# A change to a kernel

A Trainium2 kernel in raw Bass. Each change is traced through the code before it is run; then its result is given, and at the end why.

## The inputs

The reference program's inputs, by name, type and shape:

~~~text
L0_attn_x: float32 [8, 256, 128]
L0_attn_wq: float32 [1024, 128]
L0_attn_w_kv_down: float32 [64, 128]
L0_attn_w_k_up: float32 [1024, 64]
L0_attn_w_v_up: float32 [1024, 64]
L0_attn_wo: float32 [128, 1024]
L0_ffn_gate_w: float32 [128, 8]
L0_ffn_gate_b: float32 [8]
L0_ffn_w1: float32 [8, 128, 512]
L0_ffn_b1: float32 [8, 512]
L0_ffn_w2: float32 [8, 512, 128]
L0_ffn_b2: float32 [8, 128]
~~~

## The kernel

This version passes the check below. Parts that the changes do not touch are left out, as marked.

~~~python
from contextlib import ExitStack
import numpy as np
import concourse.bass as bass
from concourse import mybir
F32 = mybir.dt.float32
F32R = mybir.dt.float32r
BF16 = mybir.dt.bfloat16
I32 = mybir.dt.int32
U32 = mybir.dt.uint32
ALU = mybir.AluOpType
ACT = mybir.ActivationFunctionType
X_AXIS = mybir.AxisListType.X
P = 128
B, S, C = 8, 256, 128
NT = B * S // P
H, HD = 16, 64
HALF = HD // 2
LAT = 64
NG = 4
HPG = H // NG
NP = H // 2
NI = 2 * NG
E, FF = 8, 512
FB = FF // P
TOP_K = 2
NR = NT + E - 2
FW = FF + FB
LN_EPS = 1e-5
NEG = -1e30
SW = P + S
NQ = 4
TQ = NT // NQ
QW = TQ * P
DW = LAT + E
LEAD = 5
G_LEAD = LEAD * NP
TURNS = ((0, 2), (2, 4), (4, 8), (8, 12), (12, 16))
W_PARTS = NG
TWO_J = 20
COUNT_SLOT = 18
SCATTER_SLOT = 22
GATHER_SLOT = G_LEAD + 3
GATHER_ORDER = (10, 11, 0, 1, 2, 3, 12, 13, 4, 5, 6, 7, 8, 9, 14, 15)
FINALS = {48: 0, 50: 5, 52: 1, 54: 2, 56: 3, 58: 6, 60: 4}
FINAL_ORDER = tuple(FINALS.values()) + (7,)
Z_PART = 18
def host_constants():
    f = np.float32
    inv = (f(1.0) / f(10000.0) ** (np.arange(0, HD, 2, dtype=f) / f(HD))).astype(f)
    ang = np.arange(S, dtype=f)[None, :] * np.tile(inv, HPG)[:, None]
# ... lines 51 to 63 left out
def wait(eng, s, v):
    if not isinstance(v, int) or v > 0:
        eng.wait_ge(s, v)
def build(nc, x, wqT, w_dgT, w_kupT, w_vup, woT, gate_b, w1, b1, w2, b2,
          c_rot, c_ident, c_mask, c_before, c_expert, c_excl, c_incl, c_tile, out):
    with ExitStack() as ctx:
        def sb(name, shape, dt=F32):
            return ctx.enter_context(nc.sbuf_tensor(name, shape, dt))
        def sem(name):
            return ctx.enter_context(nc.semaphore(name))
        bank = [ctx.enter_context(nc.psum_tensor(f"bank{i}", [P, 512], F32)) for i in range(8)]
        s_bank, t_bank, j_bank, w_bank, o_bank, y_bank = bank[0:2], bank[2:4], bank[4], bank[5], bank[6], bank[7]
        sorted_x = nc.dram_tensor("sorted_x", [NR * P, C], F32).ap()
        sorted_g = nc.dram_tensor("sorted_g", [NR * P, C], F32).ap()
        ident = sb("ident", [P, P])
        eye2 = sb("eye2", [P, LAT], F32R)
        mask = sb("mask", [P, SW])
        x_sb = sb("x_sb", [P, NT, C])
# ... lines 82 to 106 left out
        pexp = sb("pexp", [P, 2, 2, SW])
        probs = sb("probs", [P, 2, 2, SW])
        probsT = sb("probsT", [P, 2, 2, SW])
        ctxT = sb("ctxT", [P, NP, S])
        y_keep = sb("y_keep", [P, LEAD, 2 * C])
        gated = sb("gated", [P, 2 * C])
        res = sb("res", [P, 2 * C])
        wdg = sb("wdg", [C, DW])
        wdg_h = sb("wdg_h", [C, DW], F32R)
        wdg_l = sb("wdg_l", [C, DW], F32R)
        z = sb("z", [P, NR, C])
        wv_sb = z[:, 0:4, :].rearrange("p n c -> p (n c)").rearrange("p (n l) -> p n l", l=LAT)
        wo_sb = z[:, 4:12, :]
# ... lines 120 to 151 left out
        wkup = w1_sb[:, H * HD:2 * H * HD]
# ... lines 153 to 155 left out
        NC_IN = 5
# ... lines 157 to 159 left out
        wk_in = [sem(f"wk_in{i}") for i in range(2)]
# ... lines 161 to 165 left out
        m_in = sem("m_in")
# ... lines 167 to 184 left out
        vo_done = sem("vo_done")
# ... lines 186 to 196 left out
        tile_ready = sem("tile_ready")
# ... lines 198 to 209 left out
        probsT_ready = sem("probsT_ready")
        pv_done = sem("pv_done")
        ctx_ready = sem("ctx_ready")
        y_step = sem("y_step")
        y_read = sem("y_read")
        res_ready = sem("res_ready")
        out_done = sem("out_done")
        xs_in = sem("xs_in")
        xsT_done = sem("xsT_done")
        xsT_ready = sem("xsT_ready")
        h_done = sem("h_done")
        hid_ready = sem("hid_ready")
        w1_ready = sem("w1_ready")
# ... lines 223 to 228 left out
        w_part = [slice(i * S, (i + 1) * S) for i in range(W_PARTS)]
        def program(start, slot, finish, experts):
            start()
            for g in range(B * NP):
                if g == G_LEAD:
                    finish(LEAD - 1)
                    experts()
                slot(g)
            finish(B - 1)
        def scaler(g, i, k):
            busy = SCATTER_SLOT <= g - 1 < SCATTER_SLOT + NT or GATHER_SLOT <= g - 1 < GATHER_SLOT + NT
            return "pool" if k or not busy else ("vector", "scalar")[i]
        def take_turns(eng, g, i, k):
            if g and scaler(g - 1, i, k) != scaler(g, i, k):
                eng.wait_ge(probs_ready[i][k], g)
        def turned_to(u):
            t0, t1 = TURNS[u]
            return (bank[0], o_bank, w_bank, w_bank, w_bank)[u][:, 0:(t1 - t0) * P]
        def latents_to(u):
            t0, t1 = TURNS[u]
            return (bank[1], bank[0], w_bank, w_bank, w_bank)[u][0:DW, 0:(t1 - t0) * P]
        def tokens(u):
            return slice(TURNS[u][0] * P, TURNS[u][1] * P)
        def logits_at(u):
            return slice(0, QW) if u > 1 else tokens(u)
        def over_tiles(eng, step):
            step(-1, 1)
            step(0, 0)
            step(1, 1)
            with eng.Fori(1, NR // 2 - 1) as m:
                step(2 * m, 0)
                step(2 * m + 1, 1)
            step(NR - 2, 0)
            step(NR - 1, 1)
        def experts_of(engine, first, count):
            return nc.values_load_multi_w_load_instructions(
                tile_e[0:1, bass.ds(first, count)], engines=[engine], min_val=0, max_val=E - 1)[1]
        def has(t, lead):
            return not isinstance(t, int) or 0 <= t + lead < NR
        def bank_of(m):
            return bank[4 + m % 2] if m < NI or m - NI >= TWO_J else j_bank
        half_rows = [slice(HD * i, HD * i + HD) for i in range(2)]
        block = ctx.enter_context(nc.Block())
        def place_halves(eng, n, halves):
            for half in halves:
                for pair in range(2):
                    eng.dma_start(qk_sb[half::2, :, 2 * (n % NG) + pair, :],
                                  staged[HD * pair:HD * pair + HD, n % 2, half]).then_inc(qk_in[n % NG], 16)
        @block.sync
        def _(sp):
            def place(n, halves=(0, 1)):
                sp.wait_ge(staged_ready, 2 * n + 2)
                wait(sp, scores_done, 2 * n + 2 - NP)
                place_halves(sp, n, halves)
            def start():
                xv = x.rearrange("b (n p) c -> p (b n) c", p=P)
                def rows_in(u):
                    n = slice(*TURNS[u])
                    sp.dma_start(x_sb[:, n, :], xv[:, n, :]).then_inc(x_in[u], 16)
                rows_in(0)
                sp.dma_start(wq_in[:, 0:S], wqT[:, 0:S]).then_inc(wq_in_done[0], 16)
                sp.dma_start(rot[:], c_rot).then_inc(rot_in, 16)
                rows_in(1)
                sp.dma_start(wq_in[:, S:], wqT[:, S:]).then_inc(wq_in_done[1], 16)
                sp.dma_start(wv_sb, w_vup).then_inc(w_in, 16)
                sp.dma_start(wo_sb, woT).then_inc(w_in, 16)
                sp.dma_start(mask[:, 0:P], c_mask).then_inc(m_in, 16)
                sp.dma_start(mask[:, 2 * P:3 * P], c_mask).then_inc(m_in, 16)
                sp.dma_start(gb[:], gate_b.rearrange("(a e) -> a e", a=1).broadcast_to([P, E])).then_inc(gb_in, 16)
                rows_in(2)
                place(0, (0,))
                place(1)
                rows_in(3)
                place(2)
                rows_in(4)
                place(3)
                for dst, src in ((cex[:], c_expert), (cexcl[:], c_excl), (cincl[:], c_incl),
                                 (cbef, c_before), (ctile[:], c_tile[0:1])):
                    sp.dma_start(dst, src).then_inc(c_in, 16)
            def expert_weights(k):
                if k == 0:
                    sp.wait_ge(wq_low, W_PARTS)
                    sp.wait_ge(wk_low, W_PARTS)
                    w1_view = w1_sb[:].rearrange("p (e f) -> p e f", e=E)
                    sp.dma_start(w1_view[:, :, 0:FF], w1.rearrange("e c f -> c e f")).then_inc(f_in, 16)
                    sp.dma_start(w1_view[:, :, FF:FW], b1).then_inc(f_in, 16)
                elif k == 1:
                    for i in range(FB):
                        sp.dma_start(w2_sb[:, i], w2.rearrange("e (k p) c -> k p e c", p=P)[i]).then_inc(f_in, 16)
                else:
                    sp.dma_start(b2_all[:], b2.rearrange("e c -> (e c)").rearrange("(a n) -> a n", a=1)
                                 .broadcast_to([P, E * C])).then_inc(fb_in, 16)
                    sp.wait_ge(zero_ready, 1)
                    sp.dma_start(sorted_x.rearrange("(j p) c -> p j c", p=P),
                                 zeros.unsqueeze(1).broadcast_to([P, NR, C])).then_inc(zero_out, 16)
            def store(k):
                b = FINAL_ORDER[k]
                sp.wait_ge(res_ready, k + 1)
                sp.dma_start(out[b].rearrange("(n p) c -> p n c", p=P),
                             res[:].rearrange("p (n c) -> p n c", c=C)).then_inc(out_done, 16)
            def load(first, last):
                sp.dma_start(z[:, first:last, :],
                             sorted_x.rearrange("(j p) c -> p j c", p=P)[:, first:last, :]).then_inc(xs_in, 16)
            def slot(g):
                if g in FINALS:
                    store(FINAL_ORDER.index(FINALS[g]))
                if g == G_LEAD - 1:
                    sp.wait_ge(scattered, 16 * NT)
                    load(0, 4)
                    sp.wait_ge(xs_in, 16)
                    load(4, NR)
                if g % 2 and g + NI < B * NP:
                    place((g + NI) // 2)
                if g in (1, 3, 5):
                    expert_weights(g // 2)
            def finish(b):
                if b == B - 1:
                    store(B - 1)
            def experts():
                for q, n in enumerate((slice(0, Z_PART), slice(Z_PART, NR))):
                    sp.wait_ge(g_ready, q + 1)
                    sp.dma_start(sorted_g.rearrange("(j p) c -> p j c", p=P)[:, n, :], z[:, n, :]).then_inc(g_out, 16)
            program(start, slot, finish, experts)
            sp.wait_ge(out_done, 16 * B)
        @block.gpsimd
        def _(pool):
            def rotated(m):
                n = m // 2
                pool.wait_ge(rope_done, m + 1)
                if n >= 2:
                    pool.wait_ge(qk_in[(n - 2) % NG], 64 * ((n - 2) // NG + 1))
                pool.tensor_tensor(staged[:, n % 2, :, m % 2, :], rot_out[:, m % 2, :, 0:S], rot_out[:, m % 2, :, S:2 * S],
                                   op=ALU.add).then_inc(staged_ready, 1)
            def scale(g):
                for i in range(2):
                    for k, c in enumerate(rows):
                        if scaler(g, i, k) == "pool":
                            take_turns(pool, g, i, k)
                            pool.wait_ge(rden_ready, g + 1)
                            wait(pool, probsT_done, 2 * g - 3 + i)
                            pool.tensor_scalar(probs[:, g % 2, i, c], pexp[:, g % 2, i, c], rden[:, g % 2, i, k:k + 1],
                                               1.0, ALU.mult, ALU.mult).then_inc(probs_ready[i][k], 1)
            def scatter(n):
                if n == 0:
                    pool.wait_ge(zero_out, 16)
                    pool.wait_ge(pos_ready, 1)
                pool.indirect_dma_start(
                    out=sorted_x, out_offset=bass.IndirectOffsetOnAxis(ap=pos[:, n:n + 1], axis=0),
                    in_=xn[:, n, :], in_offset=None).then_inc(scattered, 16)
            def gather(n):
                pool.wait_ge(scattered, 16 * NT)
                pool.wait_ge(g_out, 32)
                pool.indirect_dma_start(
                    out=gate[:, n, :], out_offset=None, in_=sorted_g,
                    in_offset=bass.IndirectOffsetOnAxis(ap=pos[:, n:n + 1], axis=0)).then_inc(g_in[n // 2], 16)
            def rstd(u):
                n = slice(*TURNS[u])
                pool.wait_ge(var_ready, u + 1)
                pool.tensor_tensor(rstd_all[:, n], veps[:, n], halfneg[:, n], op=ALU.pow).then_inc(rstd_ready, 1)
            def key_low(i):
                c = w_part[i]
                pool.wait_ge(wk_high, i + 1)
                pool.tensor_tensor(wk_l[:, c], wkup[:, c], wk_h[:, c].bitcast(F32), op=ALU.subtract).then_inc(wk_low, 1)
            def start():
                pool.memset(halfneg[:], -0.5)
                pool.memset(zeros, 0.0).then_inc(zero_ready, 1)
                pool.memset(mask[:, P:2 * P], 0.0).then_inc(zero_ready, 1)
                pool.wait_ge(zero_ready, 2)
                rstd(0)
                key_low(0)
                rstd(1)
                key_low(1)
                key_low(2)
                rotated(0)
                rotated(1)
                key_low(3)
                for m in range(2, 7):
                    rotated(m)
                scale(0)
                rotated(7)
            def slot(g):
                if g + 1 < B * NP and g != G_LEAD:
                    scale(g + 1)
                if SCATTER_SLOT <= g < SCATTER_SLOT + NT:
                    scatter(g - SCATTER_SLOT)
                if GATHER_SLOT <= g < GATHER_SLOT + NT:
                    gather(GATHER_ORDER[g - GATHER_SLOT])
                if g + NI < B * NP:
                    rotated(g + NI)
                if g in (1, 5, 9):
                    rstd(2 + g // 4)
            def finish(b):
                if b == LEAD - 1:
                    scale(G_LEAD + 1)
            def experts():
                ids = [None] * 2
                def own_weights(t, i):
                    wait(pool, h_done, t - 1)
                    wait(pool, hid_ready, t - 1)
                    pool.tensor_copy(w1_own[:, i, :], w1_sb[:, bass.ds(ids[i] * FW, FW)]).then_inc(w1_ready, 1)
                def step(t, i):
                    if has(t, 2):
                        if i == 0:
                            ids[:] = experts_of(mybir.EngineType.Pool, t + 2, 2)
                        own_weights(t + 2, i)
                pool.wait_ge(tile_ready, 1)
                pool.wait_ge(f_in, 16 * (2 + FB))
                ids[:] = experts_of(mybir.EngineType.Pool, 0, 2)
                own_weights(0, 0)
                own_weights(1, 1)
                step(0, 0)
                step(1, 1)
                with pool.Fori(1, NR // 2 - 1) as m:
                    step(2 * m, 0)
                    step(2 * m + 1, 1)
            program(start, slot, finish, experts)
        @block.vector
        def _(dve):
            step = [0]
            def then(ins):
                step[0] += 1
                ins.then_inc(dve_step, 1)
                dve.wait_ge(dve_step, step[0])
            def rotate(m):
                dve.wait_ge(proj_done, m + 1)
                wait(dve, staged_ready, m - 1)
                dve.tensor_tensor(rot_out[:, m % 2], bank_of(m)[:].unsqueeze(1).broadcast_to([P, 2, 2 * S]), rot[:],
                                  op=ALU.mult).then_inc(rope_done, 1)
            def row_max(g):
                dve.wait_ge(scores_done, g + 1)
                wait(dve, exp_done, 2 * g - 2)
                for i in range(2):
                    for k, c in enumerate(rows):
                        t = dve.tensor_tensor_reduce(masked[:, g % 2, i, c], s_bank[i][:, c], mask[:, c], -1.0, -NEG * 1e8,
                                                     ALU.add, ALU.min, negmax[:, g % 2, i, k:k + 1])
                    t.then_inc(masked_ready, 1)
            def denominators(g):
                dve.wait_ge(exp_done, 2 * g + 2)
                dve.reciprocal(rden[:, g % 2].rearrange("p i k -> p (i k)"),
                               rowsum[:, g % 2].rearrange("p i k -> p (i k)")).then_inc(rden_ready, 1)
            def scale(g):
                for i in range(2):
                    for k, c in enumerate(rows):
                        if scaler(g, i, k) == "vector":
                            take_turns(dve, g, i, k)
                            dve.wait_ge(rden_ready, g + 1)
                            wait(dve, probsT_done, 2 * g - 3 + i)
                            dve.tensor_scalar(probs[:, g % 2, i, c], pexp[:, g % 2, i, c], rden[:, g % 2, i, k:k + 1],
                                              None, ALU.mult).then_inc(probs_ready[i][k], 1)
            def stats(u, first=0, last=TQ):
                tiles = range(*TURNS[u])[first:last]
                dve.wait_ge(x_in[u], 16)
                for n in tiles:
                    m = dve.bn_stats(st6[:, n, :], x_sb[:, n, :])
                then(m)
                for n in tiles:
                    m = dve.bn_aggr(mv[:, n, :], st6[:, n, :])
                then(m)
            def variances(u):
                n = slice(*TURNS[u])
                dve.tensor_scalar(veps[:, n], mv[:, n, 1], LN_EPS, None, ALU.add).then_inc(var_ready, 1)
            def normalise(u):
                dve.wait_ge(rstd_ready, u + 1)
                for n in range(*TURNS[u]):
                    dve.tensor_scalar(xn[:, n, :], x_sb[:, n, :], mv[:, n, 0:1], rstd_all[:, n:n + 1],
                                      ALU.subtract, ALU.mult).then_inc(xn_ready, 1)
            def turned_low(u):
                dve.wait_ge(xT_high, u + 1)
                c = tokens(u)
                dve.tensor_tensor(xnT_l[:, c], turned_to(u), xnT_h[:, c].bitcast(F32), op=ALU.subtract).then_inc(xT_low, 1)
            def latents_low(u):
                dve.wait_ge(latT_high, u + 1)
                c = tokens(u)
                dve.tensor_tensor(latT[LAT:P, c], latents_to(u)[0:LAT, :], latT[0:LAT, c].bitcast(F32),
                                  op=ALU.subtract).then_inc(latT_low, 1)
# ... lines 504 to 511 left out
            def best(q):
                dve.wait_ge(lg_ready, q + 1)
                for k in range(q * TQ, (q + 1) * TQ):
                    last = dve.max(top[:, k, :], lg[:, k, :])
                then(last)
            def best_at(q):
                for k in range(q * TQ, (q + 1) * TQ):
                    last = dve.max_index(topi[:, k, :], top[:, k, :], lg[:, k, :])
                then(last)
# ... lines 521 to 539 left out
            def places():
                then(dve.tensor_tensor(rank[:], rank[:], hot[:], op=ALU.mult))
                then(dve.tensor_reduce(place_f[:], rank[:], X_AXIS, ALU.add))
                dve.tensor_copy(pos[:], place_f[:]).then_inc(pos_ready, 1)
            def tile_experts():
                then(dve.tensor_tensor(cmp[:], cum[0:1, 1, :].unsqueeze(1).broadcast_to([1, NR, E]), ctile[:], op=ALU.is_le))
                then(dve.tensor_reduce(tef[:], cmp[:], X_AXIS, ALU.add))
                dve.tensor_scalar(tile_e[:], tef[:], float(E - 1), None, ALU.min).then_inc(tile_ready, 1)
            def weight_low(s_high, v, lo, hi, whole, k, s_low):
                dve.wait_ge(s_high, v)
                dve.scalar_tensor_tensor(out=lo, in0=whole, scalar=k, in1=hi.bitcast(F32), op0=ALU.mult,
                                         op1=ALU.subtract).then_inc(s_low, 1)
            def query_low(i):
                c = w_part[i]
                weight_low(wq_high, i + 1, wq_l[:, c], wq_h[:, c], wq_in[:, c], HD ** -0.5, wq_low)
            def start():
                dve.memset(ones16[:], 1.0).then_inc(hot_ready, 1)
                stats(0)
                variances(0)
                weight_low(wd_high, 1, wdg_l[:], wdg_h[:], wdg[:], 1.0, wd_low)
                stats(1)
                variances(1)
                normalise(0)
                query_low(0)
                turned_low(0)
                latents_low(0)
                dve.wait_ge(rot_in, 16)
                rotate(0)
                rotate(1)
                normalise(1)
                query_low(1)
                turned_low(1)
                rotate(2)
                query_low(2)
                latents_low(1)
                rotate(3)
                query_low(3)
                rotate(4)
                rotate(5)
                dve.wait_ge(m_in, 32)
                dve.wait_ge(zero_ready, 2)
                row_max(0)
                rotate(6)
                row_max(1)
                denominators(0)
                rotate(7)
                logits(0)
            def take_y(b):
                dve.wait_ge(y_step, NP * b + NP)
                dve.tensor_copy(y_keep[:, b, :], y_bank[:, 0:2 * C]).then_inc(y_read, 1)
            def finalise(b):
                k = FINAL_ORDER.index(b)
                dve.wait_ge(g_in[b], 32)
                g2 = gate[:, 2 * b:2 * b + 2, :].rearrange("p n c -> p (n c)")
                if b >= LEAD:
                    dve.wait_ge(y_step, NP * b + NP)
                    m = dve.tensor_tensor(gated[:], y_bank[:, 0:2 * C], g2, op=ALU.mult)
                    m.then_inc(y_read, 1)
                    dve.wait_ge(y_read, b + 1)
                else:
                    then(dve.tensor_tensor(gated[:], y_keep[:, b, :], g2, op=ALU.mult))
                wait(dve, out_done, 16 * k)
                dve.tensor_tensor(res[:], gated[:], x_sb[:, 2 * b:2 * b + 2, :].rearrange("p n c -> p (n c)"),
                                  op=ALU.add).then_inc(res_ready, 1)
            def slot(g):
                if g % NP == 2 and 0 < g // NP < LEAD:
                    take_y(g // NP - 1)
                if g in FINALS and FINALS[g] >= LEAD:
                    finalise(FINALS[g])
# ... lines 609 to 613 left out
                    logits(g // 4)
                if g + 2 < B * NP:
                    row_max(g + 2)
                if g + 1 < B * NP and g != G_LEAD:
                    denominators(g + 1)
                    scale(g + 1)
                if g + NI < B * NP:
                    rotate(g + NI)
                if g == 0:
                    stats(2, 0, 2)
                if g == 1:
                    stats(2, 2, 4)
                    variances(2)
                if g == 2:
# ... lines 628 to 661 left out
                if g == COUNT_SLOT + 3:
                    places()
                if g == COUNT_SLOT + 4:
                    tile_experts()
                if g in FINALS and FINALS[g] < LEAD:
                    finalise(FINALS[g])
            def finish(b):
                if b == B - 1:
                    finalise(b)
                else:
                    denominators(G_LEAD + 1)
                    scale(G_LEAD + 1)
            def experts():
                def turned_rows(t, i):
                    dve.wait_ge(xsT_done, t + 1)
                    wait(dve, h_done, t - 1)
                    dve.tensor_copy(xsT[:, i, :], bank[i][:, 0:P]).then_inc(xsT_ready, 1)
                ids = [None] * 2
                dve.wait_ge(tile_ready, 1)
                dve.wait_ge(fb_in, 16)
                def step_of(t, i):
                    if has(t, 2):
                        turned_rows(t + 2, i)
                    if has(t, 0) and i == 0:
                        ids[:] = experts_of(mybir.EngineType.DVE, t, 2)
                    if has(t, 0):
                        dve.wait_ge(e_done, t + 1)
                        dve.tensor_tensor(z[:, bass.ds(t, 1), :].rearrange("p a c -> p (a c)"), bank[6 + i][:, 0:C],
                                          b2_all[:, bass.ds(ids[i] * C, C)], op=ALU.add).then_inc(z_ready, 1)
                turned_rows(0, 0)
                take_y(LEAD - 1)
                over_tiles(dve, step_of)
            program(start, slot, finish, experts)
        @block.scalar
        def _(act):
            def exponentials(g, i):
                act.wait_ge(masked_ready, 2 * g + i + 1)
                for k, c in enumerate(rows):
                    wait(act, probs_ready[i][k], g - 1)
                    e = act.activation(pexp[:, g % 2, i, c], masked[:, g % 2, i, c], ACT.Exp,
                                       bias=negmax[:, g % 2, i, k:k + 1], scale=-1.0,
                                       accum_out=rowsum[:, g % 2, i, k:k + 1])
                e.then_inc(exp_done, 1)
            def scale(g):
                for i in range(2):
                    for k, c in enumerate(rows):
                        if scaler(g, i, k) == "scalar":
                            take_turns(act, g, i, k)
                            act.wait_ge(rden_ready, g + 1)
                            wait(act, probsT_done, 2 * g - 3 + i)
                            act.mul(probs[:, g % 2, i, c], pexp[:, g % 2, i, c],
                                    rden[:, g % 2, i, k:k + 1]).then_inc(probs_ready[i][k], 1)
            def turned_probs(g):
                wait(act, pv_done, g - 1)
                for i in range(2):
                    act.wait_ge(probsT_done, 2 * g + i + 1)
                    act.copy(probsT[:, g % 2, i, :], t_bank[i][:, 0:SW]).then_inc(probsT_ready, 1)
            def ctx_out(g):
                act.wait_ge(pv_done, g + 1)
                wait(act, y_step, g + 1 - NP)
                act.copy(ctxT[:, g % NP, :], o_bank[:, 0:S]).then_inc(ctx_ready, 1)
            def turned(u):
                act.wait_ge(xT_done, u + 1)
                act.copy(xnT_h[:, tokens(u)], turned_to(u)).then_inc(xT_high, 1)
            def latents_high(u):
                act.wait_ge(latT_done, u + 1)
                act.copy(latT[0:LAT, tokens(u)], latents_to(u)[0:LAT, :]).then_inc(latT_high, 1)
            def logits_out(u):
                act.wait_ge(latT_done, u + 1)
                wait(act, lat_turned, u - 1)
                act.copy(lgT[LAT:DW, logits_at(u)], latents_to(u)[LAT:DW, :]).then_inc(lgT_ready, 1)
            def latents_copied(q):
                src = y_bank if q == 0 else w_bank
                act.wait_ge(lat_turned, q + 1)
                act.copy(lat_all[:, q * TQ:(q + 1) * TQ, :].rearrange("p n l -> p (n l)"),
                         src[:, 0:TQ * LAT]).then_inc(lat_copied, 1)
            def query_high(i):
                c = w_part[i]
                act.wait_ge(wq_in_done[min(i, 1)], 16)
                act.mul(wq_h[:, c], wq_in[:, c], HD ** -0.5).then_inc(wq_high, 1)
            def key_high(i):
                c = w_part[i]
                act.wait_ge(wk_in[min(i, 1)], 16)
                act.copy(wk_h[:, c], wkup[:, c]).then_inc(wk_high, 1)
            def start():
                act.dma_start(wdg[:], w_dgT).then_inc(wd_in, 16)
                act.dma_start(ident[:], c_ident).then_inc(id_in, 16)
                act.dma_start(wkup[:, 0:S], w_kupT[:, 0:S]).then_inc(wk_in[0], 16)
                act.dma_start(wkup[:, S:], w_kupT[:, S:]).then_inc(wk_in[1], 16)
                act.wait_ge(wd_in, 16)
                act.copy(wdg_h[:], wdg[:]).then_inc(wd_high, 1)
                query_high(0)
                key_high(0)
                act.wait_ge(id_in, 16)
                act.copy(eye2[0:LAT, :], ident[0:LAT, 0:LAT])
                act.copy(eye2[LAT:P, :], ident[LAT:P, LAT:P]).then_inc(eye_ready, 1)
                turned(0)
                latents_high(0)
                query_high(1)
                key_high(1)
                query_high(2)
                key_high(2)
                act.wait_ge(staged_ready, 2)
                place_halves(act, 0, (1,))
                turned(1)
                query_high(3)
                key_high(3)
                latents_high(1)
                logits_out(0)
                logits_out(1)
                act.wait_ge(vo_done, 1)
                for i in range(2):
                    act.copy(vo_sb[:, 4 * i:4 * i + 4, :].rearrange("p n c -> p (n c)"), bank[2 + i][:]).then_inc(vo_ready, 1)
                latents_copied(0)
                exponentials(0, 0)
                exponentials(0, 1)
            def slot(g):
                if g in (4, 8, 12):
                    turned(g // 4 + 1)
                if g in (5, 9, 13):
                    latents_high(g // 4 + 1)
                if g in (7, 11, 15):
                    latents_copied(g // 4)
                if g == COUNT_SLOT + 1:
                    act.wait_ge(cnt_done, 1)
                    act.copy(counts[:], w_bank[:, 0:(NT + 1) * E]).then_inc(cnt_read, 1)
                more = g + 1 < B * NP and g != G_LEAD
                if more:
                    exponentials(g + 1, 0)
                if g > 1 and g not in (G_LEAD, G_LEAD + 1):
                    ctx_out(g - 2)
                if more:
                    exponentials(g + 1, 1)
                turned_probs(g)
                if more:
                    scale(g + 1)
                if g in (5, 9, 13):
                    logits_out(g // 4 + 1)
            def finish(b):
                g = NP * b + NP
                ctx_out(g - 2)
                if g == G_LEAD:
                    exponentials(g + 1, 0)
                ctx_out(g - 1)
                if g == G_LEAD:
                    exponentials(g + 1, 1)
                    scale(g + 1)
            def experts():
                def step(t, i):
                    if has(t, 1):
                        act.wait_ge(h_done, t + 2)
                        wait(act, e_done, t)
                        o = 1 - i
                        for k in range(FB):
                            a = act.activation(hidT[:, o, k, :], bank[4 + o][:, k * P:(k + 1) * P], ACT.Gelu,
                                               bias=w1_own[:, o, FF + k:FF + k + 1])
                        a.then_inc(hid_ready, 1)
                over_tiles(act, step)
                for n in (slice(0, Z_PART), slice(Z_PART, NR)):
                    act.wait_ge(z_ready, n.stop)
                    act.activation(z[:, n, :], z[:, n, :], ACT.Silu, scale=float(TOP_K)).then_inc(g_ready, 1)
            program(start, slot, finish, experts)
        @block.tensor
        def _(pe):
# ... lines 826 to 830 left out
            def project(m):
                b, n, g = m // NI, m % NI, m - NI
                wait(pe, rope_done, m if 0 <= g <= TWO_J else m - 1)
                if g == TWO_J + 1:
                    pe.wait_ge(cnt_read, 1)
                for half in range(2):
                    c = slice((2 * (n // 2) + half) * P, (2 * (n // 2) + half + 1) * P)
                    o, t = bank_of(m)[:, half * S:(half + 1) * S], slice(b * S, (b + 1) * S)
                    if n % 2 == 0:
                        last = split_matmul(o, (wq_h[:, c], wq_l[:, c]), (xnT_h[:, t], xnT_l[:, t]))
                    else:
                        pe.matmul(o, wk_h[:, c], latT[:, t], start=True, stop=False)
                        last = pe.matmul(o, wk_l[:, c], latT[:, t], start=False, stop=True)
                last.then_inc(proj_done, 1)
            def scores(g):
                p = g % NP
                if p % 2 == 0:
                    pe.wait_ge(qk_in[p // 2], 64 * (g // NP) + 64)
                wait(pe, masked_ready, 2 * g)
                for i, r in enumerate(half_rows):
                    pe.matmul(s_bank[i][:, P:SW], qk_sb[r, 0, p, P:S], qk_sb[r, 1, p, :], start=True, stop=True)
                for i, r in enumerate(half_rows):
                    m = pe.matmul(s_bank[i][:, 0:P], qk_sb[r, 0, p, 0:P], qk_sb[r, 1, p, 0:P], start=True, stop=True)
                m.then_inc(scores_done, 1)
            def turn(g):
                for i in range(2):
                    wait(pe, probsT_ready, 2 * g + i - 1)
                    for k in range(3):
                        if k < 2:
                            pe.wait_ge(probs_ready[i][k], g + 1)
                        t = pe.transpose(t_bank[i][:, k * P:(k + 1) * P], probs[:, g % 2, i, k * P:(k + 1) * P], ident[:])
                    t.then_inc(probsT_done, 1)
            def values(g):
                b = g // NP
                if g == G_LEAD:
                    pe.wait_ge(z_ready, NR)
                wait(pe, ctx_ready, g)
                pe.wait_ge(probsT_ready, 2 * g + 2)
                for i, r in enumerate(half_rows):
                    pe.matmul(o_bank[r, 0:S], lat_all[:, 2 * b, :], probsT[:, g % 2, i, 0:S], start=True, stop=False)
                for i, r in enumerate(half_rows):
                    m = pe.matmul(o_bank[r, P:S], lat_all[:, 2 * b + 1, :], probsT[:, g % 2, i, S:SW], start=False, stop=True)
                m.then_inc(pv_done, 1)
            def output(g):
                b, p = g // NP, g % NP
                if p == 0:
                    wait(pe, y_read, b)
                if g == 0:
                    pe.wait_ge(lg_ready, 1)
                pe.wait_ge(ctx_ready, g + 1)
                for i in range(2):
                    m = pe.matmul(y_bank[:, i * C:(i + 1) * C], ctxT[:, p, i * P:(i + 1) * P], vo_sb[:, p, :],
                                  start=(p == 0 and i == 0), stop=(p == NP - 1), skip_group_check=True)
                m.then_inc(y_step, 1)
            def turn_rows(u):
                if u == 2:
                    pe.wait_ge(rope_done, NI)
                elif u > 2:
                    pe.wait_ge(lat_copied, u - 1)
                    pe.wait_ge(lg_ready, u - 1)
                for k, n in enumerate(range(*TURNS[u])):
                    pe.wait_ge(xn_ready, n + 1)
                    t = pe.transpose(turned_to(u)[:, k * P:(k + 1) * P], xn[:, n, :], ident[:])
                t.then_inc(xT_done, 1)
            def latents(u):
                if u == 0:
                    pe.wait_ge(wd_low, 1)
                pe.wait_ge(xT_low, u + 1)
                c = tokens(u)
                split_matmul(latents_to(u), (wdg_h[:], wdg_l[:]), (xnT_h[:, c], xnT_l[:, c])).then_inc(latT_done, 1)
            def turn_latents(q):
                pe.wait_ge(latT_low, q + 2)
                pe.wait_ge(lgT_ready, q + 2)
                if q == 0:
                    pe.wait_ge(eye_ready, 1)
                o = y_bank if q == 0 else w_bank
                for n in range(TQ):
                    k = (TQ * q + n) * P
                    pe.matmul(o[:, n * LAT:(n + 1) * LAT], latT[:, k:k + P], eye2[:], start=True, stop=True)
                for n in range(TQ):
                    m = pe.transpose(o[:, TQ * LAT + n * E:TQ * LAT + (n + 1) * E], lgT[LAT:DW, n * P:(n + 1) * P],
                                     ident[LAT:DW, LAT:DW])
                m.then_inc(lat_turned, 1)
# ... lines 914 to 921 left out
                              hot16[:, n:n + 1, :].broadcast_to([P, NT - 1 - n, E]),
                              start=False, stop=(n == NT - 2), skip_group_check=True)
                for n in range(NT):
                    m = pe.matmul(w_bank[:, NT * E:(NT + 1) * E], ones16[:], hot16[:, n, :], start=False, stop=(n == NT - 1),
                                  skip_group_check=True)
                m.then_inc(cnt_done, 1)
            def value_output_weights():
                pe.wait_ge(w_in, 32)
                for h in range(H):
                    r = slice(HD * (h % 2), HD * (h % 2) + HD)
                    m = pe.matmul(bank[2 + h // 8][r, (h // 2 % 4) * C:(h // 2 % 4 + 1) * C], wv_sb[r, h // 2, :],
                                  wo_sb[r, h // 2, :], start=True, stop=True)
                m.then_inc(vo_done, 1)
            def start():
                pe.wait_ge(id_in, 16)
                turn_rows(0)
                latents(0)
                pe.wait_ge(wq_low, 1)
                project(0)
                pe.wait_ge(wk_low, 1)
                pe.wait_ge(latT_low, 1)
                project(1)
                turn_rows(1)
                pe.wait_ge(wq_low, 2)
                project(2)
                latents(1)
                pe.wait_ge(wk_low, 2)
                project(3)
                value_output_weights()
                pe.wait_ge(wq_low, 3)
                project(4)
                turn_latents(0)
                pe.wait_ge(wk_low, 3)
                project(5)
                scores(0)
                pe.wait_ge(wq_low, 4)
                project(6)
                scores(1)
                pe.wait_ge(wk_low, 4)
                project(7)
                pe.wait_ge(vo_ready, 2)
                pe.wait_ge(lat_copied, 1)
            def slot(g):
                if g + 2 < B * NP:
                    scores(g + 2)
                if g + NI < B * NP:
                    project(g + NI)
                turn(g)
                if g in (3, 7, 11):
                    turn_rows(g // 4 + 2)
                if g in (4, 8, 12):
                    latents(g // 4 + 1)
                if g in (6, 10, 14):
                    turn_latents(g // 4)
                if g == COUNT_SLOT:
                    count_tokens()
                if g > 1 and g not in (G_LEAD, G_LEAD + 1):
                    output(g - 2)
                if g > 0 and g != G_LEAD:
                    values(g - 1)
            def turn_tile(t, i):
                wait(pe, xsT_ready, t - 1)
                pe.transpose(bank[i][:, 0:P], z[:, t, :], ident[:]).then_inc(xsT_done, 1)
            def finish(b):
                g = NP * b + NP
                output(g - 2)
                values(g - 1)
                if g == G_LEAD:
                    pe.wait_ge(masked_ready, 2 * G_LEAD + 4)
                    pe.wait_ge(xs_in, 16)
                    turn_tile(0, 0)
                output(g - 1)
            def experts():
                pe.wait_ge(tile_ready, 1)
                pe.wait_ge(f_in, 16 * (2 + FB))
                pe.wait_ge(rope_done, NI * (LEAD + 1))
                ids = [None] * 2
                def step(t, i):
                    o = 1 - i
                    if has(t, 1):
                        pe.wait_ge(xsT_ready, t + 2)
                        pe.wait_ge(w1_ready, t + 2)
                        wait(pe, hid_ready, t)
                        for k in range(FB):
                            m = pe.matmul(bank[4 + o][:, k * P:(k + 1) * P], w1_own[:, o, k * P:(k + 1) * P], xsT[:, o, :],
                                          start=True, stop=True)
                        m.then_inc(h_done, 1)
                    if has(t, 2):
                        turn_tile(t + 2, i)
                    if has(t, 0) and i == 0:
                        ids[:] = experts_of(mybir.EngineType.PE, t, 2)
                    if has(t, 0):
                        e = ids[i]
                        pe.wait_ge(hid_ready, t + 1)
                        if t == 1:
                            pe.wait_ge(xs_in, 32)
                            pe.wait_ge(y_read, LEAD)
                        wait(pe, z_ready, t - 1)
                        for k in range(FB):
                            m = pe.matmul(bank[6 + i][:, 0:C], hidT[:, i, k, :],
                                          w2_sb[:, k, :, :].rearrange("p e c -> p (e c)")[:, bass.ds(e * C, C)],
                                          start=(k == 0), stop=(k == FB - 1))
                        m.then_inc(e_done, 1)
                for t in range(-1, NR):
                    step(t, t % 2)
            program(start, slot, finish, experts)
def kernel(**inputs):
# ... lines 1029 to 1032 left out
    arrays = {
# ... lines 1034 to 1036 left out
        "w_kupT": np.tile(by_half(g["L0_attn_w_k_up"]), (2, 1)),
# ... lines 1038 to 1048 left out
    aps = {k: nc.dram_tensor(f"in_{k}", v.shape, mybir.dt.from_np(v.dtype), kind="ExternalInput").ap()
           for k, v in arrays.items()}
    out = nc.dram_tensor("out", (B, S, C), F32, kind="ExternalOutput").ap()
# ... lines 1052 to 1055 left out
~~~

## The check

Each version is built for the chip and then run in the instruction-level simulator with its race detector on. The run must end, and the outputs must be finite and agree with the reference within bounds. A version can fail by a data race, a semaphore race, a deadlock, NaN or inf, wrong values, a read of memory that it has not written, or a refusal by the build. The simulator fills memory that was never written with NaN and refuses most reads of bytes that still belong to an earlier tile. The race detector takes semaphore waits and drains, with what follows from them, as order. Queue order serves between TensorE's matmuls and transposes, except in the row-tile case below; on another engine it does not order a compute instruction's write after an earlier compute instruction's read, whatever the distance. It also counts as data races, when nothing orders them, two engines on one PSUM bank and 32-partition quadrant, reads included; two matmuls from different row tiles of one tiling mode into one bank and quadrant; and two Pool instructions in which different Q7 cores both read or both write the same 16 partitions, the cores being counted from each operand's start partition. A wait on an engine's compute instruction covers its earlier compute instructions. Most reads of SBUF or PSUM bytes last written under another tensor's name are refused, padding included.

## Change 1, to the kernel above

~~~diff
--- before.py
+++ after.py
@@ -110,7 +110,7 @@
         ctxT = sb("ctxT", [P, NP, S])
         y_keep = sb("y_keep", [P, LEAD, 2 * C])
         gated = sb("gated", [P, 2 * C])
-        res = sb("res", [P, 2 * C])
+        res = sb("res", [P, 2, 2 * C])
         wdg = sb("wdg", [C, DW])
         wdg_h = sb("wdg_h", [C, DW], F32R)
         wdg_l = sb("wdg_l", [C, DW], F32R)
@@ -237,6 +237,8 @@
             finish(B - 1)
         def scaler(g, i, k):
             busy = SCATTER_SLOT <= g - 1 < SCATTER_SLOT + NT or GATHER_SLOT <= g - 1 < GATHER_SLOT + NT
+            if g >= B * NP - 3:
+                return ("vector", "pool")[i]
             return "pool" if k or not busy else ("vector", "scalar")[i]
         def take_turns(eng, g, i, k):
             if g and scaler(g - 1, i, k) != scaler(g, i, k):
@@ -287,13 +289,14 @@
                     sp.dma_start(x_sb[:, n, :], xv[:, n, :]).then_inc(x_in[u], 16)
                 rows_in(0)
                 sp.dma_start(wq_in[:, 0:S], wqT[:, 0:S]).then_inc(wq_in_done[0], 16)
+                rows_in(1)
                 sp.dma_start(rot[:], c_rot).then_inc(rot_in, 16)
-                rows_in(1)
                 sp.dma_start(wq_in[:, S:], wqT[:, S:]).then_inc(wq_in_done[1], 16)
+                sp.dma_start(wkup[:, S:], w_kupT[:, S:]).then_inc(wk_in[1], 16)
+                sp.dma_start(mask[:, 0:P], c_mask).then_inc(m_in, 16)
+                sp.dma_start(mask[:, 2 * P:3 * P], c_mask).then_inc(m_in, 16)
                 sp.dma_start(wv_sb, w_vup).then_inc(w_in, 16)
                 sp.dma_start(wo_sb, woT).then_inc(w_in, 16)
-                sp.dma_start(mask[:, 0:P], c_mask).then_inc(m_in, 16)
-                sp.dma_start(mask[:, 2 * P:3 * P], c_mask).then_inc(m_in, 16)
                 sp.dma_start(gb[:], gate_b.rearrange("(a e) -> a e", a=1).broadcast_to([P, E])).then_inc(gb_in, 16)
                 rows_in(2)
                 place(0, (0,))
@@ -325,7 +328,7 @@
                 b = FINAL_ORDER[k]
                 sp.wait_ge(res_ready, k + 1)
                 sp.dma_start(out[b].rearrange("(n p) c -> p n c", p=P),
-                             res[:].rearrange("p (n c) -> p n c", c=C)).then_inc(out_done, 16)
+                             res[:, k % 2].rearrange("p (n c) -> p n c", c=C)).then_inc(out_done, 16)
             def load(first, last):
                 sp.dma_start(z[:, first:last, :],
                              sorted_x.rearrange("(j p) c -> p j c", p=P)[:, first:last, :]).then_inc(xs_in, 16)
@@ -409,17 +412,14 @@
             def slot(g):
                 if g + 1 < B * NP and g != G_LEAD:
                     scale(g + 1)
+                if g + NI < B * NP:
+                    rotated(g + NI)
                 if SCATTER_SLOT <= g < SCATTER_SLOT + NT:
                     scatter(g - SCATTER_SLOT)
                 if GATHER_SLOT <= g < GATHER_SLOT + NT:
                     gather(GATHER_ORDER[g - GATHER_SLOT])
-                if g + NI < B * NP:
-                    rotated(g + NI)
                 if g in (1, 5, 9):
                     rstd(2 + g // 4)
-            def finish(b):
-                if b == LEAD - 1:
-                    scale(G_LEAD + 1)
             def experts():
                 ids = [None] * 2
                 def own_weights(t, i):
@@ -436,12 +436,13 @@
                 ids[:] = experts_of(mybir.EngineType.Pool, 0, 2)
                 own_weights(0, 0)
                 own_weights(1, 1)
+                scale(G_LEAD + 1)
                 step(0, 0)
                 step(1, 1)
                 with pool.Fori(1, NR // 2 - 1) as m:
                     step(2 * m, 0)
                     step(2 * m + 1, 1)
-            program(start, slot, finish, experts)
+            program(start, slot, lambda b: None, experts)
         @block.vector
         def _(dve):
             step = [0]
@@ -557,20 +558,20 @@
                 stats(0)
                 variances(0)
                 weight_low(wd_high, 1, wdg_l[:], wdg_h[:], wdg[:], 1.0, wd_low)
+                normalise(0)
+                query_low(0)
                 stats(1)
                 variances(1)
-                normalise(0)
-                query_low(0)
                 turned_low(0)
+                normalise(1)
                 latents_low(0)
                 dve.wait_ge(rot_in, 16)
                 rotate(0)
-                rotate(1)
-                normalise(1)
                 query_low(1)
                 turned_low(1)
+                rotate(1)
+                query_low(2)
                 rotate(2)
-                query_low(2)
                 latents_low(1)
                 rotate(3)
                 query_low(3)
@@ -598,8 +599,8 @@
                     dve.wait_ge(y_read, b + 1)
                 else:
                     then(dve.tensor_tensor(gated[:], y_keep[:, b, :], g2, op=ALU.mult))
-                wait(dve, out_done, 16 * k)
-                dve.tensor_tensor(res[:], gated[:], x_sb[:, 2 * b:2 * b + 2, :].rearrange("p n c -> p (n c)"),
+                wait(dve, out_done, 16 * (k - 1))
+                dve.tensor_tensor(res[:, k % 2], gated[:], x_sb[:, 2 * b:2 * b + 2, :].rearrange("p n c -> p (n c)"),
                                   op=ALU.add).then_inc(res_ready, 1)
             def slot(g):
                 if g % NP == 2 and 0 < g // NP < LEAD:
@@ -617,8 +618,6 @@
                 if g + 1 < B * NP and g != G_LEAD:
                     denominators(g + 1)
                     scale(g + 1)
-                if g + NI < B * NP:
-                    rotate(g + NI)
                 if g == 0:
                     stats(2, 0, 2)
                 if g == 1:
@@ -665,12 +664,13 @@
                     tile_experts()
                 if g in FINALS and FINALS[g] < LEAD:
                     finalise(FINALS[g])
+                if g + NI < B * NP:
+                    rotate(g + NI)
             def finish(b):
                 if b == B - 1:
                     finalise(b)
                 else:
-                    denominators(G_LEAD + 1)
-                    scale(G_LEAD + 1)
+                    dve.wait_ge(tile_ready, 1)
             def experts():
                 def turned_rows(t, i):
                     dve.wait_ge(xsT_done, t + 1)
@@ -689,6 +689,8 @@
                         dve.tensor_tensor(z[:, bass.ds(t, 1), :].rearrange("p a c -> p (a c)"), bank[6 + i][:, 0:C],
                                           b2_all[:, bass.ds(ids[i] * C, C)], op=ALU.add).then_inc(z_ready, 1)
                 turned_rows(0, 0)
+                denominators(G_LEAD + 1)
+                scale(G_LEAD + 1)
                 take_y(LEAD - 1)
                 over_tiles(dve, step_of)
             program(start, slot, finish, experts)
@@ -747,7 +749,6 @@
                 act.dma_start(wdg[:], w_dgT).then_inc(wd_in, 16)
                 act.dma_start(ident[:], c_ident).then_inc(id_in, 16)
                 act.dma_start(wkup[:, 0:S], w_kupT[:, 0:S]).then_inc(wk_in[0], 16)
-                act.dma_start(wkup[:, S:], w_kupT[:, S:]).then_inc(wk_in[1], 16)
                 act.wait_ge(wd_in, 16)
                 act.copy(wdg_h[:], wdg[:]).then_inc(wd_high, 1)
                 query_high(0)
@@ -769,12 +770,12 @@
                 latents_high(1)
                 logits_out(0)
                 logits_out(1)
+                latents_copied(0)
+                exponentials(0, 0)
+                exponentials(0, 1)
                 act.wait_ge(vo_done, 1)
                 for i in range(2):
                     act.copy(vo_sb[:, 4 * i:4 * i + 4, :].rearrange("p n c -> p (n c)"), bank[2 + i][:]).then_inc(vo_ready, 1)
-                latents_copied(0)
-                exponentials(0, 0)
-                exponentials(0, 1)
             def slot(g):
                 if g in (4, 8, 12):
                     turned(g // 4 + 1)
@@ -792,6 +793,8 @@
                     ctx_out(g - 2)
                 if more:
                     exponentials(g + 1, 1)
+                if g == B * NP - 1:
+                    ctx_out(g - 1)
                 turned_probs(g)
                 if more:
                     scale(g + 1)
@@ -799,7 +802,8 @@
                     logits_out(g // 4 + 1)
             def finish(b):
                 g = NP * b + NP
-                ctx_out(g - 2)
+                if g == G_LEAD:
+                    ctx_out(g - 2)
                 if g == G_LEAD:
                     exponentials(g + 1, 0)
                 ctx_out(g - 1)
@@ -925,29 +929,31 @@
                     m = pe.matmul(w_bank[:, NT * E:(NT + 1) * E], ones16[:], hot16[:, n, :], start=False, stop=(n == NT - 1),
                                   skip_group_check=True)
                 m.then_inc(cnt_done, 1)
-            def value_output_weights():
+            def value_output_weights(first, last):
                 pe.wait_ge(w_in, 32)
-                for h in range(H):
-                    r = slice(HD * (h % 2), HD * (h % 2) + HD)
+                for h in range(first, last):
+                    r = half_rows[h % 2]
                     m = pe.matmul(bank[2 + h // 8][r, (h // 2 % 4) * C:(h // 2 % 4 + 1) * C], wv_sb[r, h // 2, :],
                                   wo_sb[r, h // 2, :], start=True, stop=True)
-                m.then_inc(vo_done, 1)
+                if last == H:
+                    m.then_inc(vo_done, 1)
             def start():
                 pe.wait_ge(id_in, 16)
                 turn_rows(0)
                 latents(0)
                 pe.wait_ge(wq_low, 1)
                 project(0)
+                turn_rows(1)
                 pe.wait_ge(wk_low, 1)
                 pe.wait_ge(latT_low, 1)
                 project(1)
-                turn_rows(1)
                 pe.wait_ge(wq_low, 2)
                 project(2)
                 latents(1)
+                value_output_weights(0, 4)
                 pe.wait_ge(wk_low, 2)
                 project(3)
-                value_output_weights()
+                value_output_weights(4, 8)
                 pe.wait_ge(wq_low, 3)
                 project(4)
                 turn_latents(0)
@@ -956,9 +962,11 @@
                 scores(0)
                 pe.wait_ge(wq_low, 4)
                 project(6)
+                value_output_weights(8, 12)
                 scores(1)
                 pe.wait_ge(wk_low, 4)
                 project(7)
+                value_output_weights(12, H)
                 pe.wait_ge(vo_ready, 2)
                 pe.wait_ge(lat_copied, 1)
             def slot(g):
@@ -966,7 +974,8 @@
                     scores(g + 2)
                 if g + NI < B * NP:
                     project(g + NI)
-                turn(g)
+                if g < B * NP - 2:
+                    turn(g)
                 if g in (3, 7, 11):
                     turn_rows(g // 4 + 2)
                 if g in (4, 8, 12):
@@ -979,6 +988,8 @@
                     output(g - 2)
                 if g > 0 and g != G_LEAD:
                     values(g - 1)
+                if g >= B * NP - 2:
+                    turn(g)
             def turn_tile(t, i):
                 wait(pe, xsT_ready, t - 1)
                 pe.transpose(bank[i][:, 0:P], z[:, t, :], ident[:]).then_inc(xsT_done, 1)
~~~

### Trace

1. The hunks, in order.
- `res` becomes `[P, 2, 2 * C]`, which adds 1 KiB per partition.
- `scaler` sends g >= 61 to vector (i=0) or pool (i=1).
- SP start: `rows_in(1)` goes before `rot`. The second `wkup` load moves from ACT to SP (`wk_in[1]`). The mask loads go before `wv_sb` and `wo_sb`.
- `store(k)` reads `res[:, k % 2]`.
- Pool slot: `rotated` goes before scatter and gather. `scale(G_LEAD + 1)` moves into `experts`.
- DVE start: `normalise(0)`, `query_low(0)`, `normalise(1)`, `rotate(1)` and `query_low(2)` are reordered around their neighbours.
- `finalise` waits for `16 * (k - 1)` and writes `res[:, k % 2]`.
- DVE slot: `rotate(g + NI)` moves to the end.
- DVE finish waits for `tile_ready`. Denominators and scale of 41 move behind `turned_rows(0, 0)`.
- ACT start: the `wkup` load is gone, and the `vo_sb` copies follow `exponentials(0, ·)`.
- ACT end: `ctx_out(62)` goes before `turned_probs(63)`, and finish is adjusted.
- PE: `value_output_weights` is split into four parts. `turn_rows(1)` goes before `project(1)`. `turn` goes last in slots 62 and 63.

2. `res` space: growth is 1 KiB and declarations are left out, so no total can be formed. The operands stay `[P, 256]` fp32 in SBUF, with the later dim stepping inside the row, so they are legal.

3. `scaler` at 60 to 61. At g=60, g-1=59 is outside 43..58, so every part is pool's. At 61, i=0 is vector's, and `take_turns` waits `probs_ready[0][k]` >= 61 before DVE increments it. The i=1 part stays with pool. Reuse of `probs` is guarded by `probsT_done, 2 * g - 3 + i`, which is `turn(g-2)`'s count for i. Both lines close the question.

4. SP loads. `wk_in[1]` still has one increment source, and `key_high(1)` waits for 16 on it. `m_in` is waited for at 32, its total. `w_in` is also waited for at 32, its total. Nothing in this part of SP waits on an engine, since the first such wait is `place(0, (0,))`.

5. DVE start against ACT and PE, first part. After `normalise(0)`, `query_low(0)`, `stats(1)` and `variances(1)`, `turned_low(0)` waits `xT_high` >= 1. ACT's `turned(0)` supplies that once PE's `turn_rows(0)` has run.
`normalise(1)` waits `rstd_ready` >= 2. Pool reaches `rstd(1)` after `key_low(0)`, which needs `wk_high` 1 from `key_high(0)`, and ACT issues that before `turned(0)`.
`latents_low(0)` needs `latT_high` 1. PE's `latents(0)` needs only `xT_low` 1 and `wd_low`. Then `rotate(0)` needs `proj_done` 1, and PE's `project(0)` needs `wq_low` 1. This stretch advances, with `rope_done` = 1 after it.

6. DVE start, second part. The new order is `rotate(0)`, `query_low(1)`, `turned_low(1)`, `rotate(1)`. Previously `rotate(1)` came before `turned_low(1)`. Does anything that `turned_low(1)` needs depend on `rotate(1)`?
- `query_low(1)` waits `wq_high` >= 2. ACT gives it by `query_high(1)`, right after `latents_high(0)`, so it passes.
- `turned_low(1)` runs `dve.wait_ge(xT_high, u + 1)`, that is >= 2. The only increments are in ACT's `turned(u)`, one each, so the second is `turned(1)`.
- ACT's order, untouched by the diff, is `query_high(2)`, `key_high(2)`, `act.wait_ge(staged_ready, 2)`, `place_halves(act, 0, (1,))`, `turned(1)`.
- `staged_ready` is incremented only by pool's `rotated(m)`, once each, so 2 needs `rotated(1)`.
- `rotated(1)` runs `pool.wait_ge(rope_done, m + 1)`, that is >= 2. `rope_done` is incremented only by DVE's `rotate(m)`, so it needs `rotate(1)`.
- `rotate(1)` now stands behind `turned_low(1)` in DVE's stream.

The cycle is DVE `turned_low(1)` → ACT `turned(1)` → `staged_ready` 2 → Pool `rotated(1)` → `rope_done` 2 → DVE `rotate(1)` → behind `turned_low(1)`. The values at the stop are `rope_done` = 1, `staged_ready` = 1 and `xT_high` = 1.

7. Could another path supply these counts? `turned(0)` runs once, and the later `turned` calls are in slots 4, 8 and 12, after ACT's start. SP only waits on `staged_ready`. Each wait sits in the engine's own instruction stream, and the Trainium skill's architecture page gives each engine its own stream that meets the others only through semaphores. Nothing later in DVE's stream can overtake a blocked wait. PE has meanwhile done `turn_rows(1)` and `project(1)`, and `project(2)` needs only `wq_low` 2, which `query_low(1)` gives, and `rope_done` 1. `latents(1)` then blocks on `xT_low` 2, which is part of the same stall. The hidden `slot` lines come after start and cannot help.

8. Remaining places: `out_done`. `finalise` with k=2 waits 16, while `store(0)` and `store(1)` may both be in flight. `finalise(5)` at k=1 waits for 0, and `store(1)` waits only for `res_ready` 2. Both stores increment `out_done`. The skill's DMA page says that such a shared count can be filled by the later DMA's early engines. That makes a semaphore race on slots 50 to 52, but start never ends, so the run does not get there.

9. DVE `rotate` at slot end. PE's `project(g+8)` in slot g needs at most `rotate(g+7)`, from DVE slot g-1. Printed waits in DVE slot g-1 reach no further than PE slot g-1. `finalise(5)` at slot 50 needs `output(47)`, from PE slot 49. The left-out slot lines are not judged.

10. Tail. In slot 63 PE runs `output(61)`, `values(62)`, `turn(63)`. ACT runs `ctx_out(61)`, `ctx_out(62)`, `turned_probs(63)`. `values(62)` needs `ctx_ready` 62 and `probsT_ready` 126, both given before ACT waits for `pv_done` 63. This closes.

11. `value_output_weights` writes banks 2 and 3, with heads 0–7 in bank 2 and 8–15 in bank 3. The `vo_done` increment follows head 15. ACT's `vo_sb` copies wait for it, and no earlier ACT work in start needs `project(7)`. `turn(0)` writes bank 2 only after `vo_ready` 2, so the banks are safe.

12. Weighing. The cycle in step 6 holds on every schedule and is met in the start section, before any output or routing work. The `out_done` race is later and only possible. The forecast is a deadlock, with DVE, ACT, Pool and then PE stuck during start.

Verdict before the run: it deadlocks (chance of passing: 2 in 100).

### Result

The version deadlocked.

~~~text
DeadlockException: Deadlock detected!
simulate(): machine quiescent with 34 timeline(s) still parked — deadlock:
  core 0 I-1354: parked on SemWait { wait: SyncWait { sync_type: semaphore, id: 125, ant_name: Some("xT_high"), wait_mode: sem_ge_imm, wait_value: Some(2), wait_reg: None }, receive_overhead_ns: 7 }
  core 0 I-2573: parked on SemWait { wait: SyncWait { sync_type: semaphore, id: 151, ant_name: Some("staged_ready"), wait_mode: sem_ge_imm, wait_value: Some(2), wait_reg: None }, receive_overhead_ns: 4 }
  core 0 I-312: parked on SemWait { wait: SyncWait { sync_type: semaphore, id: 150, ant_name: Some("rope_done"), wait_mode: sem_ge_imm, wait_value: Some(2), wait_reg: None }, receive_overhead_ns: 35 }
  core 0 I-3944: parked on SemWait { wait: SyncWait { sync_type: semaphore, id: 126, ant_name: Some("xT_low"), wait_mode: sem_ge_imm, wait_value: Some(2), wait_reg: None }, receive_overhead_ns: 29 }
[cut]
~~~

## Trying a fix

Step 6's cycle: the parked `xT_high` 2, `staged_ready` 2 and `rope_done` 2 are its waits; `xT_low` 2 is PE's in `latents(1)`. The list is cut. `rotate(1)` must precede `turned_low(1)`. Step 8's `out_done` race needs `store(k)` to await earlier stores.

~~~diff
--- before.py
+++ after.py
@@ -328,4 +328,5 @@
                 b = FINAL_ORDER[k]
                 sp.wait_ge(res_ready, k + 1)
+                wait(sp, out_done, 16 * k)
                 sp.dma_start(out[b].rearrange("(n p) c -> p n c", p=P),
                              res[:, k % 2].rearrange("p (n c) -> p n c", c=C)).then_inc(out_done, 16)
@@ -569,6 +570,6 @@
                 rotate(0)
                 query_low(1)
+                rotate(1)
                 turned_low(1)
-                rotate(1)
                 query_low(2)
                 rotate(2)
~~~

`rotate(1)` needs only `project(1)`; its input from `latents_low(0)` and `normalise(1)`, which PE's `turn_rows(1)` ahead of it needs, come earlier, so `rope_done` reaches 2 and ACT reaches `turned(1)`. The new SP wait orders each store's increments after those counted by `finalise`, while `res` stays double-buffered; it adds no cycle because the awaited stores are already issued. The left-out slot lines, against the later `rotate`, remain the main risk. Chance of passing: 80 in 100.

The patched version passed the check.

The pass confirms that start now ends; the patched version was not run on a chip. The patch cures the cycle and gives up part of the reorder and two stores in flight. "`rotate(1)` must precede `turned_low(1)`" is too strong: `turned(1)` could precede ACT's `staged_ready` wait. The sentence that the race needs `store(k)` to await earlier stores is too strong as well: an `out_done` per `res` half would keep both stores in flight. The patch was not run without the SP wait, so the need for that wait rests on step 8 alone.

## Why change 1 failed

The rule comes from the code: each wait needs an increment that can still be issued, and none can be if it stands behind that same wait, directly or through other engines' waits. ACT had `turned(1)` behind its `staged_ready` wait before the change too, but DVE ran `rotate(1)` ahead of `turned_low(1)`, which kept the cycle open. A chip would hang too: the cycle is in the program's own semaphores, and the Trainium skill's page on hangs names unsatisfiable waits as a cause.

The trace in hindsight. The forecast of a deadlock was right, and by the real cause. Step 6 decided it, and step 7 foresaw PE's wait in `latents(1)`. Step 8's `out_done` race holds on recount: at k=2 the increments of `store(1)` are ordered neither after the wait nor after those of `store(0)`. The failing run never got there, so no result proves it; the patched version orders the stores. Steps 9 and 10 were not reached in the failing run; those reorderings stay in the patched version, so the simulator accepts them there. Step 9 rightly left the unprinted `slot` lines unjudged.

To carry over. When work is reordered within one engine's stream, take each increment that now comes later and follow its waiters through the other engines, to see whether any of them stands before an increment that the moved-up wait needs.
